# Ternary-weight decayed linear attention block with feed-forward gate and residual

A Trainium2 kernel in raw Bass, and a series of changes to it. Each change is traced through the code, then its result is given.

The kernel first turns three weight matrices ternary: rows are loaded into 14 `raw` slots of `arena`, their absolute values are summed, they are rounded with `MAGIC`, clipped, transposed on PE through PSUM and stored in `ffn_q`, `proj_q` and `qkv_q`. The `ln` columns (`k[:, 0:12]`, six per half) fix `HALF` at 2, so `C` is 1024, `NCB` and `PR` are 8 and `H` is 16. It then walks `NB` blocks of two 128-token chunks: normalisation, high/low split activations, QKV and FFN matmuls, chunked attention with a decayed state, output norm, gating and residual add. The same `arena` bytes later hold `q_diag`, `k_t`, `v_tok`, `q_decay`, `k_decay`, `state`, `scores_m` and `sq`. Every order between engines comes from `Stage` semaphores: `mark` counts an instruction's completion and `Waits` emits a `wait_ge` on the consumer's queue, while `ring_bank()` hands out three PSUM banks in rotation.

## The inputs

The reference program's inputs, by name, type and shape:

~~~text
L0_attn_x: float32 [4, 1024, 1024]
L0_attn_qkv_w: float32 [3072, 1024]
L0_attn_qkv_norm_w: float32 [1024]
L0_attn_proj_w: float32 [1024, 1024]
L0_attn_proj_norm_w: float32 [1024]
L0_attn_norm_w: float32 [1024]
L0_attn_s: float32 [16]
L0_ffn_weight: float32 [1024, 1024]
L0_ffn_bias: float32 [1024]
~~~

## The kernel

This version passes the check below.

~~~python
from contextlib import ExitStack
import concourse.bass as bass
from concourse import mybir
ALU = mybir.AluOpType
ACT = mybir.ActivationFunctionType
AX_X = mybir.AxisListType.X
F32 = mybir.dt.float32
F32R = mybir.dt.float32r
F16 = mybir.dt.float16
F8 = mybir.dt.float8e4
P = 128
BANK = 512
T = 128
CHUNKS = 2
BT = CHUNKS * T
LN_EPS = 1e-5
NORM_EPS = 1e-6
F32_EPS = 2.0 ** -23
QKV_CLIP = 1e-5
FFN_EPS = 1e-10
MAGIC = 1.5 * 2.0 ** 23
Y_SCALE = 2.0 ** 10
class Stage:
    def __init__(self, nc, ctx, name, step=1):
        self.sem, self.step, self.count = ctx.enter_context(nc.semaphore(name)), step, 0
    def mark(self, instruction):
        instruction.then_inc(self.sem, self.step)
        self.count += self.step
        return self, self.count
class Waits:
    def __init__(self):
        self.seen = {}
    def __call__(self, name, engine, *marks):
        for mark in marks:
            if mark is None:
                continue
            stage, value = mark
            if self.seen.get((name, id(stage)), 0) < value:
                engine.wait_ge(stage.sem, value)
                self.seen[(name, id(stage))] = value
def program(nc, x, qkv_w, qkv_norm_w, proj_w, proj_norm_w, norm_w, decay, ffn_w, ffn_b, out):
    batch, seq, C = x.shape
    H = decay.shape[0]
    D = C // H
    NCB = C // P
    HALF = C // BANK
    CPH = NCB // HALF
    NB = batch * seq // BT
    NCHUNK = seq // T
    assert 2 * D == P and T == P and C == HALF * BANK and seq % BT == 0
    PR = NCB
    x_rows = x.rearrange("b n c -> (b n) c")
    out_rows = out.rearrange("b n c -> (b n) c")
    with ExitStack() as ctx:
        def sb(name, shape, dt=F32):
            return ctx.enter_context(nc.sbuf_tensor(name, shape, dt))
        def ps(name, shape):
            return ctx.enter_context(nc.psum_tensor(name, shape, F32))
        def stage(name, step=1):
            return Stage(nc, ctx, name, step)
        wait_for = Waits()
        def pe_wait(*m): wait_for("pe", nc.tensor, *m)
        def dve_wait(*m): wait_for("dve", nc.vector, *m)
        def act_wait(*m): wait_for("act", nc.scalar, *m)
        def pool_wait(*m): wait_for("pool", nc.gpsimd, *m)
        def sync_wait(*m): wait_for("sync", nc.sync, *m)
        pe, dve, act, pool, sync = nc.tensor, nc.vector, nc.scalar, nc.gpsimd, nc.sync
        last_on_pool = [None]
        def on_pool(stage, issue):
            pool_wait(last_on_pool[0])
            last_on_pool[0] = stage.mark(issue())
            return last_on_pool[0]
        qkv_q = sb("qkv_q", [P, NCB, 3 * C], F8)
        ffn_q = sb("ffn_q", [P, NCB, C], F8)
        proj_q = sb("proj_q", [P, NCB, C], F32R)
        xt = sb("xt", [P, 2, CHUNKS, C])
        y = sb("y", [P, C])
        a_hi = sb("a_hi", [P, NCB, BT], F16)
        a_lo = sb("a_lo", [P, NCB, BT], F16)
        b_hi = sb("b_hi", [P, NCB, BT], F16)
        b_lo = sb("b_lo", [P, NCB, BT], F16)
        b_full = sb("b_full", [P, 2, CPH, P])
        gate = sb("gate", [P, CHUNKS, C])
        Q_OFF, K_OFF = 0, PR * BT * 2
        V_OFF = K_OFF + PR * BT
        O_OFF = V_OFF + CHUNKS * C
        QL_OFF = O_OFF
        ST_OFF = QL_OFF + 2 * C
        SM_OFF = ST_OFF + 2 * PR * P
        NSC = C // (2 * T)
        SQ_OFF = SM_OFF + NSC * 2 * T
        RAW = (SQ_OFF + 2 * BANK) // C
        arena = sb("arena", [P, RAW * C])
        o_hi = sb("o_hi", [P, CHUNKS, PR, T], F32R)
        o_lo = sb("o_lo", [P, CHUNKS, PR, T], F32R)
        q_diag = arena[:, Q_OFF:K_OFF].rearrange("p (r c t) -> p r c t", r=PR, c=CHUNKS)
        k_t = arena[:, K_OFF:V_OFF].rearrange("p (r t) -> p r t", r=PR)
        v_tok = arena[:, V_OFF:O_OFF].rearrange("p (c n) -> p c n", c=CHUNKS)
        q_decay = arena[:, QL_OFF:QL_OFF + C].rearrange("p (r t) -> p r t", r=PR)
        k_decay = arena[:, QL_OFF + C:QL_OFF + 2 * C]
        state = arena[:, ST_OFF:SM_OFF].rearrange("p (k r e) -> p k r e", k=2, r=PR)
        scores_m = arena[:, SM_OFF:SQ_OFF].rearrange("p (k t) -> p k t", k=NSC)
        sq = arena[:, SQ_OFF:RAW * C].rearrange("p (k r t) -> p k r t", k=2, r=CPH)
        raw = arena[:, :].rearrange("p (n c) -> p n c", c=C)
        sq_sum = sb("sq_sum", [P, 2, HALF, 2, T])
        mask = sb("mask", [P, H, T])
        lam_q = sb("lam_q", [P, PR, T])
        bias = sb("bias", [P, C])
        ident = sb("ident", [P, P])
        lam_k = sb("lam_k", [P, H])
        lam_T = sb("lam_T", [P, PR])
        s_tok = sb("s_tok", [P, H])
        s_pair = sb("s_pair", [P, PR])
        cols = sb("cols", [P, 3, NCB])
        peak = sb("peak", [P, 4])
        mean_sq = sb("mean_sq", [P, P])
        to_end = sb("to_end", [P, 1])
        mean_w = sb("mean_w", [P, 1])
        halves = sb("halves", [P, 4])
        wsum = sb("wsum", [P, 5 * NCB])
        wtot = sb("wtot", [P, 4])
        wscale = sb("wscale", [P, 12])
        ln = sb("ln", [P, 4, 24])
        og = sb("og", [P, 2, 4])
        NG = 3
        ring = ps("ring", [P, NG, BANK])
        score_ps = ps("score_ps", [P, 2, BANK])
        o_ps = ps("o_ps", [P, 2, CPH, T])
        kv_ps = ps("kv_ps", [P, PR, D])
        ring_free = [()] * NG
        ring_at = [0]
        def ring_bank():
            b = ring_at[0] % NG
            ring_at[0] += 1
            pe_wait(*ring_free[b])
            return b
        const_dma = [stage(f"const_dma{i}", 16) for i in range(7)]
        c_norm = [const_dma[i].mark(act.dma_start(cols[:, i, :], w.rearrange("(a p) -> p a", p=P), allow_slow_non_contiguous=True))
                  for i, w in enumerate((qkv_norm_w, norm_w, proj_norm_w))]
        c_bias = const_dma[3].mark(act.dma_start(bias[:, :], ffn_b.partition_broadcast(P)))
        c_stok = const_dma[4].mark(act.dma_start(s_tok[:, :], decay.partition_broadcast(P)))
        by_side = decay.rearrange("(r e) -> e r", e=2)
        c_spair = [const_dma[5 + e].mark(act.dma_start(s_pair[e * D:(e + 1) * D, :],
                                                       by_side[e].partition_broadcast(D), allow_slow_non_contiguous=True))
                   for e in range(2)]
        pool_const = stage("pool_const")
        dve_const = stage("dve_const")
        act_const = stage("act_const")
        m = on_pool(pool_const, lambda: pool.memset(ident[:, :], 0.0))
        pool_wait(m)
        ident_ready = on_pool(pool_const, lambda: pool.affine_select(
            out=ident[:, :], in_=ident[:, :], compare_op=ALU.not_equal, fill=1.0, base=0,
            pattern=[[-1, P]], channel_multiplier=1))
        diff = sq_sum[:, 0, 0, 0, :]
        t_row = sq_sum[:, 0, 0, 1, :]
        d_iota = on_pool(pool_const, lambda: pool.iota(diff, pattern=[[1, T]], base=0, channel_multiplier=-1,
                                           allow_small_or_imprecise_dtypes=True))
        t_iota = on_pool(pool_const, lambda: pool.iota(t_row, pattern=[[1, T]], base=0, channel_multiplier=0,
                                           allow_small_or_imprecise_dtypes=True))
        e_iota = on_pool(pool_const, lambda: pool.iota(to_end[:, :], pattern=[[1, 1]], base=T, channel_multiplier=-1,
                                           allow_small_or_imprecise_dtypes=True))
        ones_ready = dve_const.mark(dve.memset(mean_w[:, :], 1.0 / C))
        dve_const.mark(dve.memset(halves[:, 0:2], -0.5))
        dve_const.mark(dve.memset(halves[:, 2:3], 0.5))
        halves_ready = dve_const.mark(dve.memset(halves[:, 3:4], -0.5))
        def decay_tables():
            def start():
                dve_wait(d_iota, c_stok, *c_spair)
                dve_const.mark(dve.tensor_scalar(diff, diff, 0.0, None, ALU.max))
                dve_const.mark(dve.tensor_scalar(s_tok[:, :], s_tok[:, :], -1.0, None, ALU.mult))
                neg_s = dve_const.mark(dve.tensor_scalar(s_pair[:, :], s_pair[:, :], -1.0, None, ALU.mult))
                act_wait(neg_s, t_iota, e_iota)
                act_const.mark(act.activation(lam_T[:, :], s_pair[:, :], ACT.Exp, scale=float(T)))
                act_const.mark(act.activation(lam_k[:, :], s_tok[:, :], ACT.Exp, scale=to_end[:, 0:1]))
            def decays(r):
                for h in (2 * r, 2 * r + 1):
                    act_const.mark(act.activation(mask[:, h, :], diff, ACT.Exp, scale=s_tok[:, h:h + 1]))
                act_const.mark(act.activation(lam_q[:, r, :], t_row, ACT.Exp, scale=s_pair[:, r:r + 1]))
            def cut():
                pool_wait((act_const, act_const.count))
                on_pool(pool_const, lambda: pool.affine_select(
                    out=mask[:, :, :], in_=mask[:, :, :], compare_op=ALU.is_ge, fill=0.0, base=0,
                    pattern=[[0, H], [1, T]], channel_multiplier=-1))
            return [start] + [lambda r=r: decays(r) for r in range(PR)] + [cut]
        def channel_weights():
            dve_wait(*c_norm)
            m = dve_const.mark(dve.tensor_reduce(peak[:, 0:1], cols[:, 0, :], AX_X, ALU.max,
                                                 apply_absolute_value=True))
            pool_wait(m)
            m = on_pool(pool_const, lambda: pool.partition_all_reduce(peak[:, 1:2], peak[:, 0:1], P, bass.bass_isa.ReduceOp.max))
            dve_wait(m)
            m = dve_const.mark(dve.tensor_scalar(peak[:, 2:3], peak[:, 1:2], 1e-30, None, ALU.max))
            dve_wait(m)
            m = dve_const.mark(dve.reciprocal(peak[:, 3:4], peak[:, 2:3]))
            dve_wait(m)
            dve_const.mark(dve.tensor_scalar(cols[:, 0, :], cols[:, 0, :], peak[:, 3:4], None, ALU.mult))
            m = dve_const.mark(dve.scalar_tensor_tensor(out=cols[:, 2, :], in0=cols[:, 2, :], scalar=float(D) ** -0.5,
                                                        in1=cols[:, 1, :], op0=ALU.mult, op1=ALU.mult))
            dve_wait(m)
            cols_ready = dve_const.mark(dve.tensor_tensor(cols[:, 1, :], cols[:, 1, :], cols[:, 1, :], ALU.mult))
            return cols_ready
        def over_tokens(col, n):
            return col.unsqueeze(2).to_broadcast([P, col.shape[1], n])
        w_dma = [stage(f"w_dma{i}", 16) for i in range(RAW)]
        w_abs = stage("w_abs")
        w_round = stage("w_round")
        w_clip = stage("w_clip")
        w_turned = stage("w_turned")
        w_out_act = stage("w_out_act")
        w_out_dve = stage("w_out_dve")
        w_total = stage("w_total")
        w_sum_ps = stage("w_sum_ps")
        raw_free = [None] * RAW
        rows_to_load, held = [], [False] * RAW
        slot_of, loaded_mark = {}, [None] * RAW
        def load_more():
            while rows_to_load and not held[rows_to_load[0][3]]:
                key, w, tile, slot = rows_to_load.pop(0)
                held[slot], slot_of[key] = True, slot
                sync_wait(raw_free[slot])
                loaded_mark[slot] = w_dma[slot].mark(sync.dma_start(raw[:, slot, :], w[tile * P:(tile + 1) * P, :]))
        def release(slot, mark):
            raw_free[slot], held[slot] = mark, False
            load_more()
        w_abs_act = stage("w_abs_act")
        junk_mark = [None]
        def sum_rows(key, col):
            slot = slot_of[key]
            if col % 2:
                act_wait(loaded_mark[slot], junk_mark[0])
                mark = junk_mark[0] = w_abs_act.mark(act.activation(
                    o_lo[:, 0, :, :].rearrange("p r t -> p (r t)"), raw[:, slot, :], ACT.Abs,
                    accum_out=wsum[:, col:col + 1]))
            else:
                dve_wait(loaded_mark[slot])
                mark = w_abs.mark(dve.tensor_reduce(wsum[:, col:col + 1], raw[:, slot, :], AX_X, ALU.add,
                                                    apply_absolute_value=True))
            if key[0] == "qkv_sum":
                release(slot, mark)
        def matrix_mean(which, first, n, clip):
            dve_wait((w_abs, w_abs.count), (w_abs_act, w_abs_act.count))
            tot = w_total.mark(dve.tensor_reduce(wtot[:, which:which + 1], wsum[:, first:first + n], AX_X, ALU.add))
            b = ring_bank()
            pe_wait(tot, mean_all)
            summed = w_sum_ps.mark(pe.matmul(ring[:, b, 0:1], mean_sq[:, :], wtot[:, which:which + 1],
                                             start=True, stop=True))
            dve_wait(summed)
            scale, inv = wscale[:, 2 * which:2 * which + 1], wscale[:, 2 * which + 1:2 * which + 2]
            mark = w_total.mark(dve.tensor_scalar(scale, ring[:, b, 0:1], 1.0 / (n * P), clip, ALU.mult, ALU.max))
            ring_free[b] = (mark,)
            dve_wait(mark)
            mark = w_total.mark(dve.tensor_scalar(inv, scale, FFN_EPS if which == 0 else 0.0, None, ALU.add))
            dve_wait(mark)
            return w_total.mark(dve.reciprocal(inv, inv))
        turn = [0]
        turn_banks = [score_ps[:, 0, :], score_ps[:, 1, :]] + [o_ps[:, k, :, :].rearrange("p r t -> p (r t)") for k in range(2)]
        turn_free = [None] * len(turn_banks)
        w_round_pool = stage("w_round_pool")
        def round_rows(key, which, scaled):
            slot, inv = slot_of[key], wscale[:, 2 * which + 1:2 * which + 2]
            if slot % 2:
                pool_wait(scaled, loaded_mark[slot])
                rounded = on_pool(w_round_pool, lambda: pool.tensor_scalar(raw[:, slot, :], raw[:, slot, :], inv, MAGIC,
                                                                           ALU.mult, ALU.add))
            else:
                act_wait(scaled, loaded_mark[slot])
                rounded = w_round.mark(act.activation(raw[:, slot, :], raw[:, slot, :], ACT.Copy, scale=inv, bias=MAGIC))
            dve_wait(rounded)
            return w_clip.mark(dve.tensor_scalar(raw[:, slot, :], raw[:, slot, :], MAGIC - 1.0, MAGIC + 1.0,
                                                 ALU.max, ALU.min))
        def turn_rows(key, clipped, dest, tile):
            slot = slot_of[key]
            fits = None if dest is proj_q else False
            pe_wait(clipped, ident_ready)
            marks = []
            for half in range(HALF):
                into = turn[0] % len(turn_banks)
                bank = turn_banks[into]
                pe_wait(turn_free[into])
                for j in range(CPH):
                    cb = half * CPH + j
                    ins = pe.transpose(bank[:, j * P:(j + 1) * P], raw[:, slot, cb * P:(cb + 1) * P], ident[:, :])
                turned = w_turned.mark(ins)
                to = dest[:, half * CPH:(half + 1) * CPH, tile * P:(tile + 1) * P]
                bank = bank.rearrange("p (j t) -> p j t", j=CPH)
                turn[0] += 1
                if turn[0] % 2:
                    act_wait(turned)
                    mark = w_out_act.mark(act.activation(to, bank, ACT.Copy, bias=-MAGIC, saturate=fits))
                else:
                    dve_wait(turned)
                    mark = w_out_dve.mark(dve.tensor_scalar(to, bank, -MAGIC, None, ALU.add, saturate=fits))
                turn_free[into] = mark
                marks.append(mark)
            release(slot, turned)
            return marks
        AHEAD = 2
        def quantise(name, tiles, which, scaled, dest, after=lambda n, ready: None):
            clipped, ready = {}, {}
            for n in range(len(tiles) + AHEAD):
                if n < len(tiles):
                    clipped[n] = round_rows((name, tiles[n]), which, scaled)
                if n >= AHEAD:
                    t = tiles[n - AHEAD]
                    ready[t] = turn_rows((name, t), clipped[n - AHEAD], dest, t)
                    after(n - AHEAD, ready)
            return tuple(ready[tiles[-1]])
        mean_all = dve_const.mark(dve.memset(mean_sq[:, :], 1.0 / C))
        x_dma = [[stage(f"x_dma{s}{c}", 16) for c in range(CHUNKS)] for s in range(2)]
        out_dma = [[stage(f"out_dma{s}{c}", 16) for c in range(CHUNKS)] for s in range(2)]
        x_loaded, stored = {}, {}
        def load_x(i, c):
            row = (i * CHUNKS + c) * T
            sync_wait(stored.get((i - 2, c)))
            x_loaded[i, c] = x_dma[i % 2][c].mark(sync.dma_start(xt[:, i % 2, c, :], x_rows[row:row + T, :]))
        QKV_TILES = 3 * NCB
        rows_to_load += [(("ffn", t), ffn_w, t, t) for t in range(NCB)]
        load_more()
        for c in range(CHUNKS):
            load_x(0, c)
        rows_to_load += [(("proj", t), proj_w, t, (NCB + t) % RAW) for t in range(NCB)]
        proj_end = (2 * NCB) % RAW
        summed_first = list(range(RAW, QKV_TILES))
        rows_to_load += [(("qkv_sum", t), qkv_w, t, proj_end + n % (NCB - proj_end)) for n, t in enumerate(summed_first)]
        kept = [*range(NCB, RAW), *range(NCB)]
        rows_to_load += [(("qkv", t), qkv_w, t, t) for t in kept]
        FREE_FROM = 3 * PR * BT // C
        rows_to_load += [(("qkv", t), qkv_w, t, FREE_FROM + (t - RAW) % (RAW - FREE_FROM)) for t in summed_first]
        load_more()
        st_ln = stage("ln_small")
        st_lnp = stage("ln_pool")
        st_y = stage("y_done")
        st_yt = stage("y_turned")
        st_ahi = stage("a_hi_done")
        st_alo = stage("a_lo_done")
        st_bf = stage("b_full_done")
        st_bhi = stage("b_hi_done")
        st_blo = stage("b_lo_done")
        st_ffn = stage("ffn_ps")
        st_z = stage("z_done")
        st_gate = stage("gate_done")
        st_qk = stage("qk_ps")
        st_q = stage("q_done")
        st_k = stage("k_done")
        st_v_ps = stage("v_ps")
        st_v = stage("v_done")
        st_ql = stage("q_decay_done")
        st_kt = stage("k_turned")
        st_kl = stage("k_decay_done")
        st_kv = stage("kv_ps_done")
        st_sd = stage("state_decay")
        st_s = stage("state_done")
        st_sc = stage("scores_ps")
        st_scm = stage("scores_masked")
        st_o = stage("o_ps_done")
        st_sq = stage("sq_done")
        st_on = stage("sq_weighted")
        st_red = stage("sq_summed")
        st_ohi = stage("o_hi_done")
        st_olo = stage("o_lo_done")
        st_ss = stage("sq_total_ps")
        st_gs = stage("gamma_small")
        st_gp = stage("gamma_pool")
        st_pr = stage("proj_ps")
        st_m = stage("gated")
        st_add = stage("out_done")
        done = {}
        put_off = []
        def catch_up(left=0):
            while len(put_off) > left:
                put_off.pop(0)()
        def norm_stats(i, c):
            k = ln[:, (i % 2) * CHUNKS + c, :]
            src = xt[:, i % 2, c, :]
            dve_wait(x_loaded[i, c], done.get(("y", i - 2, c)), done.get(("z", i - 2, c)))
            for half in range(HALF):
                m = st_ln.mark(dve.bn_stats(k[:, 6 * half:6 * half + 6], src[:, half * BANK:(half + 1) * BANK]))
            dve_wait(m)
            m = st_ln.mark(dve.bn_aggr(k[:, 12:14], k[:, 0:12]))
            dve_wait(m)
            var, a, b = k[:, 13:14], k[:, 14:15], k[:, 15:17]
            m = st_ln.mark(dve.tensor_scalar(a, var, LN_EPS, None, ALU.add))
            dve_wait(m)
            m = st_ln.mark(dve.scalar_tensor_tensor(out=b, in0=a.to_broadcast([P, 2]), scalar=F32_EPS,
                                                    in1=var.to_broadcast([P, 2]), op0=ALU.mult, op1=ALU.add))
            pool_wait(m, halves_ready, ffn_scaled)
            m = on_pool(st_lnp, lambda: pool.tensor_tensor(k[:, 17:20], k[:, 14:17], halves[:, 0:3], ALU.pow))
            pool_wait(m)
            rho = on_pool(st_lnp, lambda: pool.tensor_scalar(k[:, 20:21], k[:, 18:19], Y_SCALE, None, ALU.mult))
            m = on_pool(st_lnp, lambda: pool.tensor_tensor(k[:, 21:22], k[:, 17:18], k[:, 19:20], ALU.mult))
            pool_wait(m)
            beta = on_pool(st_lnp, lambda: pool.tensor_tensor(k[:, 22:23], k[:, 21:22], wscale[:, 6:7], ALU.mult))
            done["rho", i, c], done["beta", i, c] = rho, beta
        def normalise(i, c):
            k = ln[:, (i % 2) * CHUNKS + c, :]
            dve_wait(done["rho", i, c], done.get("y_read"))
            done["y", i, c] = st_y.mark(dve.tensor_scalar(y[:, :], xt[:, i % 2, c, :], k[:, 12:13], k[:, 20:21],
                                                          ALU.subtract, ALU.mult))
        def turn_y(i, c, half):
            pe_wait(done["y", i, c], ident_ready)
            ts = slice(c * T, (c + 1) * T)
            hs = slice(half * CPH, (half + 1) * CPH)
            b = ring_bank()
            for j in range(CPH):
                cb = half * CPH + j
                ins = pe.transpose(ring[:, b, j * P:(j + 1) * P], y[:, cb * P:(cb + 1) * P], ident[:, :])
            turned = st_yt.mark(ins)
            done["y_read"] = turned
            bank = ring[:, b, :].rearrange("p (j t) -> p j t", j=CPH)
            full = b_full[:, half, :, :]
            act_wait(turned, done.get(("ffn", i - 1, c)))
            a_done = st_ahi.mark(act.activation(a_hi[:, hs, ts], bank, ACT.Copy))
            dve_wait(a_done, cols_ready, done.get(("b_lo", half)))
            wide = st_bf.mark(dve.tensor_tensor(full, bank, over_tokens(cols[:, 0, hs], T), ALU.mult))
            m = st_alo.mark(dve.tensor_tensor(a_lo[:, hs, ts], bank, a_hi[:, hs, ts], ALU.subtract))
            ring_free[b] = (m,)
            done["a", i, c] = m
            act_wait(wide, done.get(("v_ps", i - 1, c)))
            b_done = st_bhi.mark(act.activation(b_hi[:, hs, ts], full, ACT.Copy))
            def rest():
                dve_wait(b_done)
                done["b", i, c] = done["b_lo", half] = st_blo.mark(
                    dve.tensor_tensor(b_lo[:, hs, ts], full, b_hi[:, hs, ts], ALU.subtract))
            put_off.append(rest)
        def ffn(i, c, half):
            ts = slice(c * T, (c + 1) * T)
            cs = slice(half * BANK, (half + 1) * BANK)
            pe_wait(done["a", i, c], *ffn_weights)
            b = ring_bank()
            for cb in range(NCB):
                for part in (a_hi, a_lo):
                    ins = pe.matmul(ring[:, b, :], part[:, cb, ts], ffn_q[:, cb, cs],
                                    start=(cb == 0 and part is a_hi), stop=(cb == NCB - 1 and part is a_lo))
            summed = st_ffn.mark(ins)
            done["ffn", i, c] = summed
            dve_wait(summed, done["beta", i, c], c_bias, done.get(("out", i - 1, c)))
            z = st_z.mark(dve.scalar_tensor_tensor(
                out=gate[:, c, cs], in0=ring[:, b, :], scalar=ln[:, (i % 2) * CHUNKS + c, 22:23],
                in1=bias[:, cs], op0=ALU.mult, op1=ALU.add))
            done["z", i, c] = z
            ring_free[b] = (z,)
            act_wait(z)
            done["gate", i, c, half] = st_gate.mark(act.activation(gate[:, c, cs], gate[:, c, cs], ACT.Silu))
        def project_qk(i, j):
            pe_wait(*(done["b", i, c] for c in range(CHUNKS)), *qkv_ready[2 * j], *qkv_ready[2 * j + 1])
            b = ring_bank()
            for e in range(2):
                o = (2 * j + e) * P
                for cb in range(NCB):
                    for part in (b_hi, b_lo):
                        ins = pe.matmul(ring[:, b, e * BT:(e + 1) * BT], qkv_q[:, cb, o:o + P], part[:, cb, :],
                                        start=(cb == 0 and part is b_hi), stop=(cb == NCB - 1 and part is b_lo))
            summed = st_qk.mark(ins)
            act_wait(summed, alpha_ready)
            if 2 * j < PR:
                act_wait(done.get(("scores", i - 1, CHUNKS - 1)), done.get(("q_decay", i - 1, CHUNKS - 1, HALF - 1)),
                         raw_free[j])
                for e in range(2):
                    rows = slice(e * D, (e + 1) * D)
                    bank = ring[rows, b, :].rearrange("p (r c t) -> p r c t", r=2, c=CHUNKS)
                    m = st_q.mark(act.activation(q_diag[rows, 2 * j:2 * j + 2, :, e * T:(e + 1) * T], bank, ACT.Copy,
                                                 scale=wscale[rows, 7:8]))
                done["q", i, 2 * j // CPH] = m
            else:
                r = 2 * j - PR
                act_wait(done.get(("scores", i - 1, CHUNKS - 1)), done.get(("k_turned", i - 1)),
                         raw_free[(K_OFF + r * BT) // C])
                bank = ring[:, b, :].rearrange("p (r t) -> p r t", r=2)
                m = st_k.mark(act.activation(k_t[:, r:r + 2, :], bank, ACT.Copy, scale=wscale[:, 7:8]))
                done["k", i] = m
            ring_free[b] = (m,)
        def project_v(i, c, half):
            per_half = BANK // P
            first_tile = 2 * NCB + half * per_half
            ts = slice(c * T, (c + 1) * T)
            pe_wait(*(m for t in range(first_tile, first_tile + per_half) for m in qkv_ready[t]))
            b = ring_bank()
            cs = slice(half * BANK, (half + 1) * BANK)
            for cb in range(NCB):
                for part in (b_hi, b_lo):
                    ins = pe.matmul(ring[:, b, :], part[:, cb, ts],
                                    qkv_q[:, cb, 2 * C + half * BANK:2 * C + (half + 1) * BANK],
                                    start=(cb == 0 and part is b_hi), stop=(cb == NCB - 1 and part is b_lo))
            summed = st_v_ps.mark(ins)
            act_wait(summed, alpha_ready, done.get(("o", i - 1, c, HALF - 1)), raw_free[V_OFF // C + c])
            m = st_v.mark(act.activation(v_tok[:, c, cs], ring[:, b, :], ACT.Copy, scale=wscale[:, 7:8]))
            ring_free[b] = (m,)
            done["v", i, c] = m
            done["v_ps", i, c] = summed
        def decay_q(i, c, half):
            if (i * CHUNKS + c) % NCHUNK == 0:
                done["q_decay", i, c, half] = done.get("q_decay_last")
                return
            hs = slice(half * CPH, (half + 1) * CPH)
            pool_wait(done["q", i, half], tables_ready, done.get(("q_decay_read", half)))
            for e in range(2):
                rows = slice(e * D, (e + 1) * D)
                m = on_pool(st_ql, lambda: pool.tensor_tensor(q_decay[rows, hs, :], q_diag[rows, hs, c, e * T:(e + 1) * T],
                                                  lam_q[rows, hs, :], ALU.mult))
            done["q_decay", i, c, half] = done["q_decay_last"] = m
        at = {"score": 0, "o": 0, "state": 0}
        def attention(i, c, beside):
            n = (i * CHUNKS + c) % NCHUNK
            first, last = n == 0, n == NCHUNK - 1
            ts = slice(c * T, (c + 1) * T)
            old, new = at["state"] % 2, (at["state"] + 1) % 2
            masked = {}
            def scores(r):
                k = at["score"]
                at["score"] += 1
                pe_wait(done["k", i], done["q", i, 0], done["q", i, 1], done.get(("score_free", k % 2)))
                summed = st_sc.mark(pe.matmul(score_ps[:, k % 2, 0:2 * T], k_t[:, r, ts], q_diag[:, r, c, :],
                                              start=True, stop=True))
                done["scores", i, c] = summed
                dve_wait(summed, mask_ready, done.get(("masked_read", k % NSC)))
                m = st_scm.mark(dve.tensor_tensor(scores_m[:, k % NSC, :].rearrange("p (e t) -> p e t", e=2),
                                                  score_ps[:, k % 2, 0:2 * T].rearrange("p (e t) -> p e t", e=2),
                                                  mask[:, 2 * r:2 * r + 2, :], ALU.mult))
                done["score_free", k % 2] = m
                masked[r] = (k % NSC, m)
            def turn_k():
                for half in range(HALF):
                    b = ring_bank()
                    for j in range(CPH):
                        ins = pe.transpose(ring[:, b, j * P:(j + 1) * P], k_t[:, half * CPH + j, ts], ident[:, :])
                    turned = st_kt.mark(ins)
                    heads = 2 * CPH
                    dve_wait(turned, tables_ready, done.get("kv"))
                    m = st_kl.mark(dve.tensor_tensor(
                        k_decay[:, half * BANK:(half + 1) * BANK].rearrange("p (h d) -> p h d", d=D),
                        ring[:, b, :].rearrange("p (h d) -> p h d", d=D),
                        lam_k[:, half * heads:(half + 1) * heads].unsqueeze(2).to_broadcast([P, heads, D]), ALU.mult))
                    ring_free[b] = (m,)
                    done["k_decay"] = m
                done["k_turned", i] = turned
            def update_state():
                pe_wait(done["k_decay"], done["v", i, c], done.get("kv_free"))
                for r in range(PR):
                    for e in range(2):
                        hs = slice(r * P + e * D, r * P + (e + 1) * D)
                        ins = pe.matmul(kv_ps[e * D:(e + 1) * D, r, :], k_decay[:, hs], v_tok[:, c, hs],
                                        start=True, stop=True)
                done["kv"] = st_kv.mark(ins)
            def decay_state(cross_before):
                if first:
                    return [None, None]
                marks = []
                for e in range(2):
                    rows, cs = slice(e * D, (e + 1) * D), slice(e * D, (e + 1) * D)
                    pool_wait(done["state"], cross_before, tables_ready)
                    marks.append(on_pool(st_sd, lambda: pool.tensor_tensor(
                        state[rows, new, :, cs], state[rows, old, :, cs],
                        lam_T[rows, :].unsqueeze(2).to_broadcast([D, PR, D]), ALU.mult)))
                return marks
            def add_state(decayed, cross_before):
                for e in range(2):
                    rows, cs = slice(e * D, (e + 1) * D), slice(e * D, (e + 1) * D)
                    to = state[rows, new, :, cs]
                    if first:
                        dve_wait(done["kv"], state_zero, cross_before)
                        m = st_s.mark(dve.tensor_copy(to, kv_ps[rows, :, :]))
                    else:
                        dve_wait(done["kv"], decayed[e])
                        m = st_s.mark(dve.tensor_tensor(to, to, kv_ps[rows, :, :], ALU.add))
                done["state_next"] = done["kv_free"] = m
            def outputs(r):
                k = at["o"]
                half, slot = r // CPH, r % CPH
                if slot == 0:
                    pe_wait(*done.get(("o_free", k % 2), ()))
                if not first:
                    pe_wait(done["q_decay", i, c, half], done["state"])
                    done["cross"] = st_o.mark(pe.matmul(o_ps[:, k % 2, slot, :], state[:, old, r, :],
                                                        q_decay[:, r, :], start=True, stop=False,
                                                        skip_group_check=True))
                    done["q_decay_read", half] = done["cross"]
                buf, m = masked[r]
                pe_wait(m, done["v", i, c])
                for e in range(2):
                    ins = pe.matmul(o_ps[e * D:(e + 1) * D, k % 2, slot, :],
                                    v_tok[:, c, r * P + e * D:r * P + (e + 1) * D],
                                    scores_m[:, buf, e * T:(e + 1) * T], start=first, stop=True,
                                    skip_group_check=True)
                summed = st_o.mark(ins)
                done["masked_read", buf] = summed
                if slot < CPH - 1:
                    return
                done["o", i, c, half] = summed
                at["o"] += 1
                hs = slice(half * CPH, (half + 1) * CPH)
                o = o_ps[:, k % 2, :, :]
                act_wait(summed, done.get("sq_read"))
                squared = st_sq.mark(act.activation(sq[:, 0, :, :], o, ACT.Square, scale=float(D) ** -0.5))
                act_wait(done.get(("proj", i - 1, c)), cols_ready)
                for j in range(CPH):
                    hi = st_ohi.mark(act.activation(o_hi[:, c, half * CPH + j, :], o[:, j, :], ACT.Copy,
                                                    scale=cols[:, 2, half * CPH + j:half * CPH + j + 1]))
                def split():
                    dve_wait(hi)
                    for j in range(CPH):
                        r2 = half * CPH + j
                        lo = st_olo.mark(dve.scalar_tensor_tensor(
                            out=o_lo[:, c, r2, :], in0=o[:, j, :], scalar=cols[:, 2, r2:r2 + 1],
                            in1=o_hi[:, c, r2, :].bitcast(F32), op0=ALU.mult, op1=ALU.subtract))
                    done["o_free", k % 2] = (lo,)
                    done["o_lo_c", i, c] = lo
                def sum_squares():
                    dve_wait(squared, done.get("sq_read"))
                    weighted = st_on.mark(dve.tensor_tensor(sq[:, 1, :, :], sq[:, 0, :, :],
                                                            over_tokens(cols[:, 1, hs], T), ALU.mult))
                    dve_wait(weighted, done.get(("sq_total", c)))
                    for kind in range(2):
                        done["sq_read"] = st_red.mark(dve.tensor_reduce(
                            sq_sum[:, c, half, kind, :], sq[:, kind, :, :].rearrange("p r t -> p t r"), AX_X, ALU.add))
                    done["red_c", i, c] = done["sq_read"]
                put_off.extend((split, sum_squares))
            cross_before = done.get("cross")
            scores(0)
            scores(1)
            if not last:
                decayed = decay_state(cross_before)
                turn_k()
            for r in range(PR):
                for step in beside.get(r, ()):
                    step()
                if r == 2 and not last:
                    update_state()
                if r == 5 and not last:
                    add_state(decayed, cross_before)
                outputs(r)
                if r + 2 < PR:
                    scores(r + 2)
                if put_off:
                    put_off.pop(0)()
                if c + 1 < CHUNKS and r % CPH == CPH - 1:
                    decay_q(i, c + 1, r // CPH)
            if not last:
                done["state"] = done["state_next"]
                at["state"] += 1
        def output_scale(i, c):
            b = ring_bank()
            pe_wait(done["red_c", i, c], ones_ready)
            for kind in range(2):
                for half in range(HALF):
                    ins = pe.matmul(ring[:, b, kind:kind + 1], sq_sum[:, c, half, kind, :], mean_w[:, :],
                                    start=(half == 0), stop=(half == HALF - 1))
            done["sq_total", c] = summed = st_ss.mark(ins)
            k = og[:, c, :]
            dve_wait(summed, done.get(("out_half", c)))
            m = st_gs.mark(dve.tensor_scalar(k[:, 0:1], ring[:, b, 0:1], NORM_EPS, None, ALU.add))
            dve_wait(m)
            m = st_gs.mark(dve.scalar_tensor_tensor(out=k[:, 1:2], in0=k[:, 0:1], scalar=F32_EPS,
                                                    in1=ring[:, b, 1:2], op0=ALU.mult, op1=ALU.add))
            ring_free[b] = (m,)
            pool_wait(m, halves_ready, proj_scaled)
            m = on_pool(st_gp, lambda: pool.tensor_tensor(k[:, 2:3], k[:, 1:2], halves[:, 3:4], ALU.pow))
            pool_wait(m)
            done["gamma", i, c] = on_pool(st_gp, lambda: pool.tensor_tensor(k[:, 3:4], k[:, 2:3], wscale[:, 4:5], ALU.mult))
        def project_out(i, c, half):
            k = og[:, c, :]
            cs = slice(half * BANK, (half + 1) * BANK)
            pe_wait(done["o_lo_c", i, c], *proj_weights)
            b = ring_bank()
            for cb in range(NCB):
                for part in (o_hi, o_lo):
                    ins = pe.matmul(ring[:, b, :], part[:, c, cb, :], proj_q[:, cb, cs],
                                    start=(cb == 0 and part is o_hi), stop=(cb == NCB - 1 and part is o_lo))
            summed = st_pr.mark(ins)
            done["proj", i, c] = summed
            dve_wait(summed, done["gamma", i, c], done["gate", i, c, half])
            m = st_m.mark(dve.scalar_tensor_tensor(out=gate[:, c, cs], in0=ring[:, b, :], scalar=k[:, 3:4],
                                                   in1=gate[:, c, cs], op0=ALU.mult, op1=ALU.mult))
            ring_free[b] = (m,)
            done["out_half", c] = m
            pool_wait(m)
            o = xt[:, i % 2, c, cs]
            done["out", i, c] = on_pool(st_add, lambda: pool.tensor_tensor(o, o, gate[:, c, cs], ALU.add))
            if half < HALF - 1:
                return
            sync_wait(done["out", i, c])
            row = (i * CHUNKS + c) * T
            stored[i, c] = out_dma[i % 2][c].mark(sync.dma_start(out_rows[row:row + T, :], xt[:, i % 2, c, :]))
            if i + 2 < NB:
                load_x(i + 2, c)
        for t in range(NCB):
            sum_rows(("ffn", t), t)
        inv_ffn = matrix_mean(0, 0, NCB, 0.0)
        dve_wait(inv_ffn)
        ffn_scaled = w_total.mark(dve.tensor_scalar(wscale[:, 6:7], wscale[:, 0:1], 1.0 / Y_SCALE, None, ALU.mult))
        cols_ready = channel_weights()
        def sum_proj(n, ready):
            if n >= AHEAD:
                sum_rows(("proj", n - AHEAD), NCB + n - AHEAD)
        ffn_weights = quantise("ffn", range(NCB), 0, inv_ffn, ffn_q, sum_proj)
        for t in range(NCB - AHEAD, NCB):
            sum_rows(("proj", t), NCB + t)
        inv_proj = proj_scaled = matrix_mean(2, NCB, NCB, QKV_CLIP)
        to_sum = [("qkv_sum", t) for t in summed_first] + [("qkv", t) for t in kept]
        qkv_summed = [0]
        def sum_qkv():
            sum_rows(to_sum[qkv_summed[0]], 2 * NCB + qkv_summed[0])
            qkv_summed[0] += 1
        def between(n, ready):
            sum_qkv()
            catch_up()
            c = 2 * n // NCB
            step = n % (NCB // CHUNKS)
            if step == 0:
                norm_stats(0, c)
                normalise(0, c)
            elif step - 1 < HALF:
                turn_y(0, c, step - 1)
        proj_weights = quantise("proj", range(NCB), 2, inv_proj, proj_q, between)
        catch_up()
        for half in range(HALF):
            for t in range(CPH):
                sum_qkv()
            ffn(0, 0, half)
        while qkv_summed[0] < QKV_TILES:
            sum_qkv()
        for c in range(CHUNKS):
            load_x(1, c)
        inv_qkv = matrix_mean(1, 2 * NCB, QKV_TILES, QKV_CLIP)
        dve_wait(inv_qkv)
        m = w_total.mark(dve.tensor_tensor(wscale[:, 8:9], wscale[:, 2:3], peak[:, 2:3], ALU.mult))
        dve_wait(m)
        alpha_ready = w_total.mark(dve.tensor_scalar(wscale[:, 7:8], wscale[:, 8:9], 1.0 / Y_SCALE, None, ALU.mult))
        qkv_ready = {}
        BEHIND = 2
        tables = decay_tables()
        q_pad_ready = []
        ffn(0, 1, 0)
        def project_beside(n, ready):
            qkv_ready.update(ready)
            if n % 2 and tables:
                tables.pop(0)()
            if n == 1:
                ffn(0, 1, 1)
            if n == PR + 1:
                for e in range(2):
                    rows = slice(e * D, (e + 1) * D)
                    dve_wait(*raw_free[:PR // 2])
                    m = dve_const.mark(dve.memset(q_diag[rows, :, :, (1 - e) * T:(2 - e) * T], 0.0))
                q_pad_ready.append(m)
            if n % 2 and BEHIND <= n < 2 * NCB + BEHIND:
                project_qk(0, (n - 1 - BEHIND) // 2)
        quantise("qkv", range(QKV_TILES), 1, inv_qkv, qkv_q, project_beside)
        mask_ready, tables_ready = (pool_const, pool_const.count), (act_const, act_const.count)
        for half in range(HALF):
            project_v(0, 0, half)
        pool_wait((w_turned, w_turned.count))
        state_zero = on_pool(pool_const, lambda: pool.memset(state, 0.0))
        pe_wait(*q_pad_ready)
        for i in range(NB):
            more = i + 1 < NB
            for j in range(PR):
                if i > 0:
                    project_qk(i, j)
                    catch_up(max(0, 1 - j))
                    if j == 1:
                        output_scale(i - 1, 1)
                    if j in (2, 4):
                        project_out(i - 1, 1, j // 2 - 1)
                if j in (PR // 2, PR // 2 + 1):
                    decay_q(i, 0, j - PR // 2)
            if more:
                norm_stats(i + 1, 0)
                normalise(i + 1, 0)
            if i > 0:
                for half in range(HALF):
                    project_v(i, 0, half)
            during = [{r: [] for r in range(PR)} for c in range(CHUNKS)]
            for half in range(HALF):
                if i > 0:
                    for c in range(CHUNKS):
                        during[c][2 * half].append(lambda c=c, h=half: ffn(i, c, h))
                during[0][4 + 2 * half].append(lambda h=half: project_v(i, 1, h))
                during[1][4 + 2 * half].append(lambda h=half: project_out(i, 0, h))
            during[1][3].append(lambda: output_scale(i, 0))
            if more:
                during[0][1].append(lambda: norm_stats(i + 1, 1))
                during[0][5].append(lambda: turn_y(i + 1, 0, 0))
                during[0][7].append(lambda: turn_y(i + 1, 0, 1))
                during[1][1].append(lambda: normalise(i + 1, 1))
                during[1][3].append(lambda: turn_y(i + 1, 1, 0))
                during[1][5].append(lambda: turn_y(i + 1, 1, 1))
            for c in range(CHUNKS):
                attention(i, c, during[c])
            catch_up(HALF)
        catch_up()
        output_scale(NB - 1, 1)
        for half in range(HALF):
            project_out(NB - 1, 1, half)
        for i in (NB - 2, NB - 1):
            for c in range(CHUNKS):
                sync_wait(stored[i, c])
_INS = ["L0_attn_x", "L0_attn_qkv_w", "L0_attn_qkv_norm_w", "L0_attn_proj_w", "L0_attn_proj_norm_w",
        "L0_attn_norm_w", "L0_attn_s", "L0_ffn_weight", "L0_ffn_bias"]
def kernel(**inputs):
    import numpy as np
    import concourse.bacc as bacc
    from concourse.bass_utils import run_bass_kernel_spmd
    nc = bacc.Bacc("TRN2", target_bir_lowering=False, num_devices=1)
    arrays, args = {}, []
    for name in _INS:
        a = np.ascontiguousarray(inputs[name])
        arrays[f"in_{name}"] = a
        args.append(nc.dram_tensor(f"in_{name}", a.shape, mybir.dt.from_np(a.dtype), kind="ExternalInput").ap())
    shape = arrays["in_L0_attn_x"].shape
    args.append(nc.dram_tensor("out_0", shape, F32, kind="ExternalOutput").ap())
    program(nc, *args)
    result = run_bass_kernel_spmd(nc, [arrays], core_ids=[0])
    return result.results[0]["out_0"]
~~~

## The check

Each version is built for the chip and then run in the instruction-level simulator with its race detector on. The run must end, and the outputs must be finite and agree with the reference within bounds. A version can fail by a data race (a PSUM bank conflict among them), a semaphore race, a deadlock, NaN or inf, wrong values, a read of memory that it has not written, or a refusal by the build. The simulator fills memory that was never written with NaN and refuses most reads of bytes that still belong to an earlier tile.

## Change 1, to the kernel above

~~~diff
--- before.py
+++ after.py
@@ -274,15 +274,13 @@
             pe_wait(clipped, ident_ready)
             marks = []
             for half in range(HALF):
-                into = turn[0] % len(turn_banks)
-                bank = turn_banks[into]
-                pe_wait(turn_free[into])
+                b = ring_bank()
                 for j in range(CPH):
                     cb = half * CPH + j
-                    ins = pe.transpose(bank[:, j * P:(j + 1) * P], raw[:, slot, cb * P:(cb + 1) * P], ident[:, :])
+                    ins = pe.transpose(ring[:, b, j * P:(j + 1) * P], raw[:, slot, cb * P:(cb + 1) * P], ident[:, :])
                 turned = w_turned.mark(ins)
                 to = dest[:, half * CPH:(half + 1) * CPH, tile * P:(tile + 1) * P]
-                bank = bank.rearrange("p (j t) -> p j t", j=CPH)
+                bank = ring[:, b, :].rearrange("p (j t) -> p j t", j=CPH)
                 turn[0] += 1
                 if turn[0] % 2:
                     act_wait(turned)
@@ -290,7 +288,7 @@
                 else:
                     dve_wait(turned)
                     mark = w_out_dve.mark(dve.tensor_scalar(to, bank, -MAGIC, None, ALU.add, saturate=fits))
-                turn_free[into] = mark
+                ring_free[b] = (mark,)
                 marks.append(mark)
             release(slot, turned)
             return marks
~~~

This change makes `turn_rows` transpose weight rows into banks taken from `ring_bank()` and record their release in `ring_free`, instead of rotating through `turn_banks` over `score_ps` and `o_ps`. Two things are to be checked: whether `ring_free[b]` covers the last ACT or DVE read of a bank before PE rewrites it, and whether every `ring_bank()` caller sets `ring_free[b]` before the three-bank rotation returns to it.

Each half in `turn_rows` fills one ring bank with four transposes of 128 columns, and PE marks the last as `turned`. One engine reads the bank: ACT after `act_wait(turned)` when `turn[0]` is odd, otherwise DVE after `dve_wait(turned)`. `ring_free[b] = (mark,)` names that read, and `ring_bank()` runs `pe_wait(*ring_free[b])` before handing the bank out. In `turn_y`, where both engines read, DVE waits for ACT's `a_done` and `ring_free[b]` names DVE's last read. The mark therefore covers every read.

`NG` is 3 and a tile takes two banks, with `turn_y`, `ffn` and `project_qk` interleaved. Every caller assigns `ring_free[b]` in the same body before another `ring_bank()` call; the deferred `rest` of `turn_y` reads `full`, not the bank. No rotation meets a stale mark, and each wait names an instruction already emitted, so no circle can form.

`score_ps` and `o_ps` are now first written by attention. In the first chunk those matmuls use `start=True` and cover what is read: 256 columns per score bank, 512 per `o_ps` bank.

Verdict: it passes the check.

Result: the version passed the check.

## Change 2, to the kernel above

~~~diff
--- before.py
+++ after.py
@@ -164,24 +164,23 @@
         dve_const.mark(dve.memset(halves[:, 2:3], 0.5))
         halves_ready = dve_const.mark(dve.memset(halves[:, 3:4], -0.5))
         def decay_tables():
-            def start():
-                dve_wait(d_iota, c_stok, *c_spair)
-                dve_const.mark(dve.tensor_scalar(diff, diff, 0.0, None, ALU.max))
-                dve_const.mark(dve.tensor_scalar(s_tok[:, :], s_tok[:, :], -1.0, None, ALU.mult))
-                neg_s = dve_const.mark(dve.tensor_scalar(s_pair[:, :], s_pair[:, :], -1.0, None, ALU.mult))
-                act_wait(neg_s, t_iota, e_iota)
-                act_const.mark(act.activation(lam_T[:, :], s_pair[:, :], ACT.Exp, scale=float(T)))
-                act_const.mark(act.activation(lam_k[:, :], s_tok[:, :], ACT.Exp, scale=to_end[:, 0:1]))
-            def decays(r):
-                for h in (2 * r, 2 * r + 1):
-                    act_const.mark(act.activation(mask[:, h, :], diff, ACT.Exp, scale=s_tok[:, h:h + 1]))
+            dve_wait(d_iota)
+            d_pos = dve_const.mark(dve.tensor_scalar(diff, diff, 0.0, None, ALU.max))
+            dve_wait(c_stok, *c_spair)
+            dve_const.mark(dve.tensor_scalar(s_tok[:, :], s_tok[:, :], -1.0, None, ALU.mult))
+            neg_s = dve_const.mark(dve.tensor_scalar(s_pair[:, :], s_pair[:, :], -1.0, None, ALU.mult))
+            act_wait(d_pos, neg_s, t_iota, e_iota)
+            for h in range(H):
+                mask_exp = act_const.mark(act.activation(mask[:, h, :], diff, ACT.Exp, scale=s_tok[:, h:h + 1]))
+            for r in range(PR):
                 act_const.mark(act.activation(lam_q[:, r, :], t_row, ACT.Exp, scale=s_pair[:, r:r + 1]))
-            def cut():
-                pool_wait((act_const, act_const.count))
-                on_pool(pool_const, lambda: pool.affine_select(
-                    out=mask[:, :, :], in_=mask[:, :, :], compare_op=ALU.is_ge, fill=0.0, base=0,
-                    pattern=[[0, H], [1, T]], channel_multiplier=-1))
-            return [start] + [lambda r=r: decays(r) for r in range(PR)] + [cut]
+            act_const.mark(act.activation(lam_T[:, :], s_pair[:, :], ACT.Exp, scale=float(T)))
+            tables_ready = act_const.mark(act.activation(lam_k[:, :], s_tok[:, :], ACT.Exp, scale=to_end[:, 0:1]))
+            pool_wait(mask_exp)
+            mask_ready = on_pool(pool_const, lambda: pool.affine_select(
+                out=mask[:, :, :], in_=mask[:, :, :], compare_op=ALU.is_ge, fill=0.0, base=0,
+                pattern=[[0, H], [1, T]], channel_multiplier=-1))
+            return mask_ready, tables_ready
         def channel_weights():
             dve_wait(*c_norm)
             m = dve_const.mark(dve.tensor_reduce(peak[:, 0:1], cols[:, 0, :], AX_X, ALU.max,
@@ -692,9 +691,18 @@
             if n >= AHEAD:
                 sum_rows(("proj", n - AHEAD), NCB + n - AHEAD)
         ffn_weights = quantise("ffn", range(NCB), 0, inv_ffn, ffn_q, sum_proj)
+        for c in range(CHUNKS):
+            norm_stats(0, c)
+        normalise(0, 0)
         for t in range(NCB - AHEAD, NCB):
             sum_rows(("proj", t), NCB + t)
         inv_proj = proj_scaled = matrix_mean(2, NCB, NCB, QKV_CLIP)
+        for c in range(CHUNKS):
+            for half in range(HALF):
+                turn_y(0, c, half)
+            catch_up()
+            if c == 0:
+                normalise(0, 1)
         to_sum = [("qkv_sum", t) for t in summed_first] + [("qkv", t) for t in kept]
         qkv_summed = [0]
         def sum_qkv():
@@ -702,20 +710,10 @@
             qkv_summed[0] += 1
         def between(n, ready):
             sum_qkv()
-            catch_up()
-            c = 2 * n // NCB
-            step = n % (NCB // CHUNKS)
-            if step == 0:
-                norm_stats(0, c)
-                normalise(0, c)
-            elif step - 1 < HALF:
-                turn_y(0, c, step - 1)
+            if n % 2:
+                ffn(0, n // 2 // HALF, n // 2 % HALF)
         proj_weights = quantise("proj", range(NCB), 2, inv_proj, proj_q, between)
-        catch_up()
-        for half in range(HALF):
-            for t in range(CPH):
-                sum_qkv()
-            ffn(0, 0, half)
+        mask_ready, tables_ready = decay_tables()
         while qkv_summed[0] < QKV_TILES:
             sum_qkv()
         for c in range(CHUNKS):
@@ -727,30 +725,19 @@
         alpha_ready = w_total.mark(dve.tensor_scalar(wscale[:, 7:8], wscale[:, 8:9], 1.0 / Y_SCALE, None, ALU.mult))
         qkv_ready = {}
         BEHIND = 2
-        tables = decay_tables()
-        q_pad_ready = []
-        ffn(0, 1, 0)
         def project_beside(n, ready):
             qkv_ready.update(ready)
-            if n % 2 and tables:
-                tables.pop(0)()
-            if n == 1:
-                ffn(0, 1, 1)
-            if n == PR + 1:
-                for e in range(2):
-                    rows = slice(e * D, (e + 1) * D)
-                    dve_wait(*raw_free[:PR // 2])
-                    m = dve_const.mark(dve.memset(q_diag[rows, :, :, (1 - e) * T:(2 - e) * T], 0.0))
-                q_pad_ready.append(m)
             if n % 2 and BEHIND <= n < 2 * NCB + BEHIND:
                 project_qk(0, (n - 1 - BEHIND) // 2)
         quantise("qkv", range(QKV_TILES), 1, inv_qkv, qkv_q, project_beside)
-        mask_ready, tables_ready = (pool_const, pool_const.count), (act_const, act_const.count)
         for half in range(HALF):
             project_v(0, 0, half)
-        pool_wait((w_turned, w_turned.count))
-        state_zero = on_pool(pool_const, lambda: pool.memset(state, 0.0))
-        pe_wait(*q_pad_ready)
+        dve_wait((w_turned, w_turned.count))
+        state_zero = dve_const.mark(dve.memset(state, 0.0))
+        for e in range(2):
+            rows = slice(e * D, (e + 1) * D)
+            q_pad_ready = dve_const.mark(dve.memset(q_diag[rows, :, :, (1 - e) * T:(2 - e) * T], 0.0))
+        pe_wait(q_pad_ready)
         for i in range(NB):
             more = i + 1 < NB
             for j in range(PR):
~~~

This change moves block 0's normalisation, `turn_y` and `ffn` calls earlier, builds the decay tables in one pass, and zeroes `state` and the `q_diag` padding on DVE after the QKV quantisation. Two things are to be checked: whether Pool's first `q_decay` write follows the last transpose of the raw rows sharing its bytes, and whether all reads of `diff` and `t_row` precede `sum_squares` writing `sq_sum`.

`q_decay` occupies `arena` columns 8192 to 9215, slot 8 of `raw`, whose last tile is qkv tile 16. For chunk 0 `decay_q` returns early, so the first write is `decay_q(0, 1, 0)` inside the first `attention`. Its own `pool_wait` names `st_q` and `tables_ready` marks, both emitted before tile 16 is turned. Before that, DVE runs `dve_wait((w_turned, w_turned.count))`, all 80 marks; `norm_stats(1, 0)` then marks `st_ln` on DVE, and `pool_wait(m, halves_ready, ffn_scaled)` holds Pool on it. Block 1 is loaded unconditionally, so this call exists. The write follows every transpose.

`diff` and `t_row` are `sq_sum[:, 0, 0, 0, :]` and `sq_sum[:, 0, 0, 1, :]`. ACT reads them in 16 mask and 8 `lam_q` activations, and `tables_ready` is `act_const` at 26. `turn_k` runs `dve_wait(turned, tables_ready, done.get("kv"))` before `outputs(3)` puts off the first `sum_squares`, so all 24 reads are complete.

`add_state` waits for `state_zero`, and PE waits for `q_pad_ready` before any scores.

Verdict: it passes the check.

Result: the version passed the check.

## Change 3, to the kernel above

~~~diff
--- before.py
+++ after.py
@@ -313,16 +313,14 @@
             row = (i * CHUNKS + c) * T
             sync_wait(stored.get((i - 2, c)))
             x_loaded[i, c] = x_dma[i % 2][c].mark(sync.dma_start(xt[:, i % 2, c, :], x_rows[row:row + T, :]))
+        for c in range(CHUNKS):
+            load_x(0, c)
         QKV_TILES = 3 * NCB
         rows_to_load += [(("ffn", t), ffn_w, t, t) for t in range(NCB)]
-        load_more()
-        for c in range(CHUNKS):
-            load_x(0, c)
         rows_to_load += [(("proj", t), proj_w, t, (NCB + t) % RAW) for t in range(NCB)]
-        proj_end = (2 * NCB) % RAW
         summed_first = list(range(RAW, QKV_TILES))
-        rows_to_load += [(("qkv_sum", t), qkv_w, t, proj_end + n % (NCB - proj_end)) for n, t in enumerate(summed_first)]
-        kept = [*range(NCB, RAW), *range(NCB)]
+        rows_to_load += [(("qkv_sum", t), qkv_w, t, (2 * NCB + n) % RAW) for n, t in enumerate(summed_first)]
+        kept = [*range(RAW - 2, RAW), *range(RAW - 2)]
         rows_to_load += [(("qkv", t), qkv_w, t, t) for t in kept]
         FREE_FROM = 3 * PR * BT // C
         rows_to_load += [(("qkv", t), qkv_w, t, FREE_FROM + (t - RAW) % (RAW - FREE_FROM)) for t in summed_first]
~~~

This change queues block 0's `load_x` calls before all weight loads, spreads the `qkv_sum` rows over ten `raw` slots, and reorders `kept` to match. Two things are to be checked: whether each key has its entry in `slot_of` when `sum_rows` or `round_rows` looks it up, and whether each load into a `raw` slot waits through `raw_free` for the last reader of its previous tile.

The `load_more()` after the last append puts ffn rows in slots 0 to 7 and proj rows 0 to 5 in slots 8 to 13. Turning the ffn rows frees slots 0 to 7 for proj 6 and 7 and the first six `qkv_sum` rows (slots 2 to 7); turning proj 0 to 3 admits the other four (slots 8 to 11). `between(n)` sums row n only after proj n is turned, so rows 6 and 7 have entries. Proj 4 to 7 free slots 12, 13, 0 and 1 for the head of `kept`; each `qkv_sum` sum frees the slot of a later `kept` row, in list order. `round_rows` meets tile 14+k at step 14+k, after slot 6 + k % 8 was freed at step 8+k. Every lookup finds its key.

`load_more` issues `sync_wait(raw_free[slot])` before each DMA. For a `qkv_sum` row that mark is its sum, the only read. For the others it is `turned`, behind `clipped`, rounding and `scaled`, which followed all the sums of that matrix. Each reload thus follows the last reader.

Verdict: it passes the check.

Result: the version passed the check.

## Change 4, to the kernel above

~~~diff
--- before.py
+++ after.py
@@ -327,6 +327,8 @@
         FREE_FROM = 3 * PR * BT // C
         rows_to_load += [(("qkv", t), qkv_w, t, FREE_FROM + (t - RAW) % (RAW - FREE_FROM)) for t in summed_first]
         load_more()
+        for c in range(CHUNKS):
+            load_x(1, c)
         st_ln = stage("ln_small")
         st_lnp = stage("ln_pool")
         st_y = stage("y_done")
~~~

This change adds `load_x(1, c)` calls for both chunks right after the second `load_more()`, and leaves the later `load_x(1, c)` calls in place. Two things are to be checked: whether all DMA writes into `xt[:, 1, c, :]` are ordered against one another, and whether the `x_dma[1][c]` count that `norm_stats(1, c)` waits for means that every such write has landed.

The setup call and the later call each find `stored.get((i - 2, c))` empty, so neither adds a direct wait. Sync issues the first pair after proj row 5, and then qkv tile 14 into slot 2. DVE sums that tile after `dve_wait(loaded_mark[slot])`, and tile 20's load into slot 2 waits for that sum through `raw_free`. Sync passes this wait before the later `load_x(1, c)`. Both x and weight transfers have 128 partitions, hence 16 engines. The Trainium skill, "DMA: Bandwidth & Descriptors", states that a semaphore increment lands only after every earlier write from its SDMA engine. Tile 14's full count therefore means the first x writes had landed, and the second pair is ordered behind them. `load_x(3, c)`, where it exists, waits for `stored[1, c]`.

The two transfers raise `x_dma[1][c]` by 16 each, and the second overwrites `x_loaded[1, c]` with 32. No third transfer counts on that semaphore before `norm_stats(1, c)`, so 32 needs every increment of both. Both copy the same rows of `x`, so the tile is complete and correct.

Verdict: it passes the check.

Result: the version passed the check.
